# A change to a kernel

A Trainium2 kernel in Tile. Each change is traced through the code before it is run; then its result is given, and at the end why.

## The inputs

From the reference program:

~~~python
kernel_name = 'mk_perceiver_d4_seqx_r4_c9b012'
~~~

The reference program's inputs, by name, type and shape:

~~~text
x: float32 [32, 32, 256]
ctx_768: float32 [32, 257, 192]
L0_xattn_Wq: float32 [256, 256]
L0_xattn_bq: float32 [256]
L0_xattn_Wk: float32 [192, 256]
L0_xattn_bk: float32 [256]
L0_xattn_Wv: float32 [192, 256]
L0_xattn_bv: float32 [256]
L0_xattn_Wo: float32 [256, 256]
L0_xattn_bo: float32 [256]
L0_attn_Wq: float32 [256, 256]
L0_attn_Wk: float32 [256, 256]
L0_attn_Wv: float32 [256, 256]
L0_attn_Wo: float32 [256, 256]
L0_attn_Wqp: float32 [256, 256]
L0_attn_Wkp: float32 [256, 256]
L0_attn_lambda_raw: float32 [16]
L0_ffn_gate_w: float32 [256, 8]
L0_ffn_gate_b: float32 [8]
L0_ffn_w1: float32 [8, 256, 1024]
L0_ffn_b1: float32 [8, 1024]
L0_ffn_w2: float32 [8, 1024, 256]
L0_ffn_b2: float32 [8, 256]
L1_xattn_Wq: float32 [256, 256]
L1_xattn_bq: float32 [256]
L1_xattn_Wk: float32 [192, 256]
L1_xattn_bk: float32 [256]
L1_xattn_Wv: float32 [192, 256]
L1_xattn_bv: float32 [256]
L1_xattn_Wo: float32 [256, 256]
L1_xattn_bo: float32 [256]
L1_attn_w_qkv: float32 [256, 768]
L1_attn_w_out: float32 [256, 256]
L1_attn_b_out: float32 [256]
L1_attn_gamma: float32 [256]
L1_attn_beta: float32 [256]
L1_ffn_gate: float32 [256, 16]
L1_ffn_W1: float32 [16, 256, 512]
L1_ffn_b1: float32 [16, 512]
L1_ffn_W2: float32 [16, 512, 256]
L1_ffn_b2: float32 [16, 256]
L2_xattn_Wq: float32 [256, 512]
L2_xattn_Wk: float32 [192, 512]
L2_xattn_Wv: float32 [192, 512]
L2_xattn_Wo: float32 [512, 256]
L2_xattn_bo: float32 [256]
L2_attn_attention_mask: int32 [4, 512]
L2_attn_ln_attn_g: float32 [256]
L2_attn_ln_attn_b: float32 [256]
L2_attn_Wq: float32 [256, 256]
L2_attn_bq: float32 [256]
L2_attn_Wk: float32 [256, 256]
L2_attn_bk: float32 [256]
L2_attn_Wv: float32 [256, 256]
L2_attn_bv: float32 [256]
L2_attn_ln_conv_g: float32 [256]
L2_attn_ln_conv_b: float32 [256]
L2_attn_conv_w: float32 [256, 64, 4]
L2_attn_conv_b: float32 [256]
L2_attn_ln_boom_g: float32 [256]
L2_attn_ln_boom_b: float32 [256]
L2_attn_Wb: float32 [1024, 256]
L2_attn_bb: float32 [1024]
L2_attn_Wu: float32 [256, 1024]
L2_attn_bu: float32 [256]
L2_ffn_Wr: float32 [256, 8]
L2_ffn_br: float32 [8]
L2_ffn_W1: float32 [8, 256, 256]
L2_ffn_b1: float32 [8, 256]
L2_ffn_W2: float32 [8, 256, 256]
L2_ffn_b2: float32 [8, 256]
L3_xattn_Wq: float32 [256, 256]
L3_xattn_bq: float32 [256]
L3_xattn_Wk: float32 [192, 256]
L3_xattn_bk: float32 [256]
L3_xattn_Wv: float32 [192, 256]
L3_xattn_bv: float32 [256]
L3_attn_Wq: float32 [256, 16, 16]
L3_attn_Wk: float32 [256, 16, 16]
L3_attn_Wv: float32 [256, 16, 16]
L3_attn_Wout: float32 [16, 16, 256]
L3_ffn_qw: float32 [256, 256]
L3_ffn_qb: float32 [256]
L3_ffn_kw: float32 [256, 64]
L3_ffn_kb: float32 [64]
L3_ffn_vw: float32 [256, 64]
L3_ffn_vb: float32 [64]
L3_ffn_ow: float32 [256, 256]
L3_ffn_ob: float32 [256]
L3_ffn_gate_w: float32 [256, 8]
L3_ffn_w1: float32 [8, 256, 512]
L3_ffn_w2: float32 [8, 512, 256]
L3_ffn_norm1_w: float32 [256]
L3_ffn_norm2_w: float32 [256]
~~~

## The kernel

This version passes the check below. Parts that the changes do not touch are left out, as marked.

~~~python
from contextlib import ExitStack
import concourse.bass as bass
import concourse.tile as tile
from concourse import mybir
from concourse.masks import make_identity
from concourse._compat import with_exitstack
F32 = mybir.dt.float32
U32 = mybir.dt.uint32
AF = mybir.ActivationFunctionType
ALU = mybir.AluOpType
AX = mybir.AxisListType
PSUM = bass.MemoryType.PSUM
P = 128
B, S, D = 32, 32, 256
NT = B * S // P
NH = 2
HT = NT // NH
DC = 192
LK = 257
CH = ((0, 86), (86, 86), (172, 85))
CAPACITY = int(1.25 * (B * S) * 2 / 8)
MOST_ROWS = 16 * 384
EPS = 1e-5
CONST_COLS = {"hm16": 8, "hm64": 2, "bd16": 128, "causal": 32, "tri": 128, "stri": 128, "grp": 128, "cnt": 1, "tie8": 64, "tie16": 256}
COLS = [
# ... lines 26 to 31 left out
def _offsets(sizes):
    at, out = 0, {}
    for name, n in sizes:
        out[name] = slice(at, at + n)
        at += n
    return out, at
CONST_AT, N_CONST = _offsets(CONST_COLS.items())
COL_AT, N_COLS = _offsets(COLS)
class Kernel:
    def __init__(self, ctx, tc, a):
        self.tc, self.nc, self.a = tc, tc.nc, a
        self.n = 0
        self.flip = 0
        pool = lambda name, **k: ctx.enter_context(tc.tile_pool(name=name, **k))
        self.const = pool("const", bufs=1)
        self.wts = pool("wts", bufs=2)
        self.act = pool("act", bufs=2)
        self.small = pool("small", bufs=4)
        self.ps_m = pool("ps_m", bufs=2, space=PSUM)
        self.ps_s = pool("ps_s", bufs=2, space=PSUM)
        self.ps_t = pool("ps_t", bufs=2, space=PSUM)
# ... lines 53 to 55 left out
    def t(self, pool, shape, tag, bufs=None):
        self.n += 1
        kw = {} if bufs is None else {"bufs": bufs}
        return pool.tile(list(shape), F32, tag=tag, name=f"{tag}_{self.n}", **kw)
    def tu(self, pool, shape, tag, bufs=None):
        self.n += 1
        return pool.tile(list(shape), U32, tag=tag, name=f"{tag}_{self.n}", bufs=bufs)
    def mm_ps(self):
        return self.t(self.ps_m, [P, 512], "mm")
    def sc_ps(self):
        return self.t(self.ps_s, [P, 2, 512], "sc")
    def tp_ps(self):
        return self.t(self.ps_t, [P, 512], "tp")
    def mm(self, out, lhsT, rhs, start=True, stop=True):
        self.nc.tensor.matmul(out, lhsT, rhs, start=start, stop=stop)
    def copy(self, out, in_):
        self.flip ^= 1
        if self.flip:
            self.nc.vector.tensor_copy(out, in_)
        else:
            self.nc.scalar.copy(out, in_)
    def col(self, name, i):
        s = COL_AT[name].start + i
        return self.cols[:, s : s + 1]
    def cst(self, name):
        return self.consts[:, CONST_AT[name]]
    def load_w(self, ap, tag="w", bufs=8):
        k, n = ap.shape
        w = self.t(self.wts, [P, k // P, n], tag, bufs)
        self.nc.sync.dma_start(w, ap.rearrange("(c p) n -> p c n", p=P))
        return w
    def load_wc(self, ap, tag="w", bufs=8):
        n = ap.shape[1]
        w = self.t(self.wts, [P, 2, n], tag, bufs)
        self.nc.sync.dma_start(w[:, 0, :], ap[0:P, :])
        self.nc.sync.dma_start(w[0:64, 1, :], ap[P:DC, :])
        self.nc.sync.dma_start(w[64:P, 1, :], ap[P:DC, :])
        return w
    def load_row(self, name):
        ap = self.a[name]
        n = ap.shape[-1]
        w = self.t(self.wts, [P, n], "row", 6)
        self.nc.sync.dma_start(w, ap.partition_broadcast(P))
        return w
    def rsqrt(self, var, n, eps, scale=1.0):
        nc = self.nc
        a = self.t(self.small, [P, n], "rs_a")
# ... lines 103 to 112 left out
    def setup(self):
        nc, a = self.nc, self.a
        self.ident = self.t(self.const, [P, P], "ident")
# ... lines 116 to 121 left out
        for i in range(NT):
            xi = self.t(self.const, [P, D], f"x{i}")
            nc.sync.dma_start(xi, a["x"][i * P : (i + 1) * P, :])
            self.x.append(xi)
        self.consts = self.t(self.const, [P, N_CONST], "consts")
        nc.scalar.dma_start(self.consts, a["consts"])
        self.seq = self.t(self.const, [P, 16], "seq")
        nc.vector.reduce_sum(self.seq, self.cst("tie16").rearrange("p (e o) -> p e o", o=16), axis=AX.X)
        self.cols = self.t(self.const, [P, N_COLS], "cols")
        nc.scalar.dma_start(self.cols, a["cols"])
    def clear_places(self):
        z = self.t(self.act, [P, D], "h", 4)
        self.nc.gpsimd.memset(z, 0.0)
        for i in range(MOST_ROWS // (8 * P)):
            self.nc.sync.dma_start(self.xg[i * 8 * P : (i + 1) * 8 * P, :].rearrange("(p j) d -> p j d", j=8), z.unsqueeze(1).to_broadcast([P, 8, D]))
    def load_ctx(self):
        nc, a = self.nc, self.a
        self.ctxA = self.t(self.const, [P, B * LK], "ctxA")
        self.ctxB = self.t(self.const, [P, B // 2 * LK], "ctxB")
        n = 4 * LK
        for g in range(8):
            s = slice(g * n, (g + 1) * n)
            nc.scalar.dma_start(self.ctxA[:, s], a["ctxT"][0:P, s])
            r = slice(64 * (g // 4), 64 * (g // 4) + 64)
            sb = slice(g % 4 * n, (g % 4 + 1) * n)
            nc.scalar.dma_start(self.ctxB[r, sb], a["ctxT"][P:DC, s])
    def transpose_tile(self, src, dst, c0, gb=None):
        nc = self.nc
        tp = self.tp_ps()
        for c in range(2):
            nc.tensor.transpose(tp[:, c * P : (c + 1) * P], src[:, c * P : (c + 1) * P], self.ident)
        if gb is None:
            self.copy(dst[:, :, c0 : c0 + P], tp[:, 0:256].rearrange("p (c t) -> p c t", c=2))
        else:
            for c in range(2):
                nc.vector.tensor_scalar(
                    dst[:, c, c0 : c0 + P], tp[:, c * P : (c + 1) * P], self.col(gb[0], c), self.col(gb[1], c), ALU.mult, ALU.add
                )
    def norm(self, src, dst=None):
        nc = self.nc
        mv = self.t(self.small, [P, HT, 2], "mv")
        for i in range(HT):
            st = self.t(self.small, [P, 6], "st")
            nc.vector.bn_stats(st, src[i])
            nc.vector.bn_aggr(mv[:, i, :], st)
        rstd = self.rsqrt(mv[:, :, 1], HT, EPS)
        out = []
        for i in range(HT):
            h = dst[i] if dst else self.t(self.act, [P, D], "h", 4)
            nc.vector.tensor_scalar(h, src[i], mv[:, i, 0:1], rstd[:, i : i + 1], ALU.subtract, ALU.mult)
            out.append(h)
        return out
    def norm_T(self, src, dst=None, gb=None):
        halves = []
        for hf in range(NH):
            hT = self.t(self.act, [P, 2, 512], "hT", 3)
            s = slice(hf * HT, (hf + 1) * HT)
            for i, h in enumerate(self.norm(src[s], dst[s] if dst else None)):
                self.transpose_tile(h, hT, i * P, gb)
            halves.append(hT)
        return halves
    def project_T(self, dst, hT, w, nc_out, bias=None, func=AF.Identity):
        for f in range(nc_out):
            ps = self.mm_ps()
            for c in range(2):
                self.mm(ps, w[:, c, f * P : (f + 1) * P], hT[:, c, :], c == 0, c == 1)
            if bias is None and func is AF.Identity:
                self.copy(dst[:, f, :], ps)
            elif bias is None:
                self.nc.scalar.activation(dst[:, f, :], ps, func)
            else:
                self.nc.scalar.activation(dst[:, f, :], ps, func, bias=self.col(bias, f))
    def project_out(self, aT, w, n_in):
        ps = self.mm_ps()
        for c in range(n_in):
            self.mm(ps[:, 0:D], aT(c), w[:, c, :], c == 0, c == n_in - 1)
        return ps[:, 0:D]
    def add_row(self, row):
        for i in range(NT):
            self.nc.gpsimd.tensor_tensor(self.x[i], self.x[i], row, ALU.add)
    def kv_keys(self, b):
        r = slice(64 * (b // 16), 64 * (b // 16) + 64)
        return (slice(b * LK, (b + 1) * LK), r, slice(b % 16 * LK, (b % 16 + 1) * LK))
    def keys_T(self, b, w, nf, bias, pool):
        s, r, sb = self.kv_keys(b)
        kt = self.t(pool, [P, nf, LK], "kt", 2)
        for f in range(nf):
            ps = self.mm_ps()
            fs = slice(f * P, (f + 1) * P)
            self.mm(ps[:, 0:LK], w[:, 0, fs], self.ctxA[:, s], True, False)
            self.mm(ps[:, 0:LK], w[r, 1, fs], self.ctxB[r, sb], False, True)
            if bias is not None:
                self.nc.scalar.activation(kt[:, f, :], ps[:, 0:LK], AF.Identity, bias=self.col(bias, f))
            else:
                self.copy(kt[:, f, :], ps[:, 0:LK])
        return kt
    def values(self, b, w, n, row, v):
        nc = self.nc
        s, r, sb = self.kv_keys(b)
        for j, (k0, kn) in enumerate(CH):
            ps = self.mm_ps()
            self.mm(ps[0:kn, 0:n], self.ctxA[:, s.start + k0 : s.start + k0 + kn], w[:, 0, :], True, False)
            self.mm(ps[0:kn, 0:n], self.ctxB[r, sb.start + k0 : sb.start + k0 + kn], w[r, 1, :], False, True)
            if row is not None:
                nc.vector.tensor_tensor(v[0:kn, j, :], ps[0:kn, 0:n], row[0:kn, :], ALU.add)
            else:
                self.copy(v[0:kn, j, :], ps[0:kn, 0:n])
    def zeroed(self, pool, shape, tag):
        out = []
        for i in range(2):
            z = self.t(pool, shape, f"{tag}{i}", 1)
            self.nc.gpsimd.memset(z, 0.0)
            out.append(z)
        return out
    def softmax_row(self, src, p, g, scale, mx, sm):
        self.nc.scalar.activation(p[:, g, :], src, AF.Exp, bias=mx[:, g : g + 1], scale=scale, accum_out=sm[:, g : g + 1])
    def probs_T(self, p, ng, pT):
        for j, (k0, kn) in enumerate(CH):
            tp = self.tp_ps()
            for g in range(ng):
                self.nc.tensor.transpose(tp[0:kn, g * P : (g + 1) * P], p[:, g, k0 : k0 + kn], self.ident)
            self.copy(pT[0:kn, j, :], tp[0:kn, 0 : ng * P])
    def xattn_heads(self, L, heads, clip=None):
        nc, a, tc = self.nc, self.a, self.tc
        hd = 16 if heads == 16 else 64
        nf = heads * hd // P
        hpc = P // hd
        ng = heads * S // P
        scale = heads ** -0.5 if hd == 16 else hd ** -0.5
        mask = self.cst("hm16" if hd == 16 else "hm64")
        biased = hd == 16
        pre = f"L{L}_xattn_"
        one, two = (("w", 8), ("w", 8)) if nf == 2 else (("e1", 2), ("e2", 2))
        wq = self.load_w(a[pre + "Wq"], *one)
        wk = self.load_wc(a[pre + "Wk"], *one)
        wv = self.load_wc(a[pre + "Wv"], *two)
        wo = self.load_w(a[pre + "Wo"], *two)
        bo = self.load_row(pre + "bo")
        bv = self.load_row(pre + "bv") if biased else None
        with ExitStack() as st:
            wk_ = st.enter_context(tc.tile_pool(name=f"xa{L}", bufs=2))
# ... lines 263 to 271 left out
            guard = self.nan_guard(pre, wv, wk_) if clip else None
            def front(b):
                hf, c0 = b // 16, b % 16 * S
                qb = self.t(wk_, [P, nf, hpc, S], "qb", 2)
                nc.gpsimd.tensor_tensor(
                    qb,
                    qT[hf][:, :, c0 : c0 + S].unsqueeze(2).to_broadcast([P, nf, hpc, S]),
                    mask.unsqueeze(1).unsqueeze(3).to_broadcast([P, nf, hpc, S]),
                    ALU.mult,
                )
                kt = self.keys_T(b, wk, nf, pre + "bk" if biased else None, wk_)
                self.values(b, wv, nf * P, bv, vz[b % 2])
                p = self.t(wk_, [P, ng, LK], "p", 2)
                mx = self.t(self.small, [P, 4], "mx")
                sm = self.t(self.small, [P, 4], "sm")
                for gp in range(ng // 2):
                    sc = self.sc_ps()
                    for g2 in range(2):
                        g = 2 * gp + g2
                        if hd == 16:
                            self.mm(sc[:, g2, 0:LK], qb[:, g // 2, g % 2 * 4 : g % 2 * 4 + 4, :], kt[:, g // 2, :])
                        else:
                            for h2 in range(2):
                                self.mm(sc[64 * h2 : 64 * h2 + 64, g2, 0:LK], qb[:, 2 * g + h2, :, :], kt[:, 2 * g + h2, :])
                    gs = slice(2 * gp, 2 * gp + 2)
                    src = sc[:, :, 0:LK]
                    if clip:
                        src = guard["clip"](b, gp, src, clip / scale)
                    nc.vector.reduce_max(mx[:, gs], src, axis=AX.X)
                    nc.vector.tensor_scalar(mx[:, gs], mx[:, gs], -scale, None, ALU.mult)
                    for g2 in range(2):
                        self.softmax_row(src[:, g2, :], p, 2 * gp + g2, scale, mx, sm)
                rs = self.t(self.small, [P, 4], "rs")
                nc.vector.reciprocal(rs[:, 0:ng], sm[:, 0:ng])
                for g in range(ng):
                    nc.vector.tensor_scalar(p[:, g, :], p[:, g, :], rs[:, g : g + 1], None, ALU.mult)
                return p
            def back(b, p):
                hf, c0 = b // 16, b % 16 * S
                v, pT = vz[b % 2], pz[b % 2]
                self.probs_T(p, ng, pT)
                n = hpc * S
                ps = self.mm_ps()
                for f in range(nf):
                    for j in range(3):
                        self.mm(ps[:, f * n : (f + 1) * n], v[:, j, f * P : (f + 1) * P], pT[:, j, f * n : (f + 1) * n], j == 0, j == 2)
                own = self.t(wk_, [P, nf, hpc, S], "own", 2)
                nc.vector.tensor_tensor(
                    own,
                    ps[:, 0 : nf * n].rearrange("p (f h q) -> p f h q", f=nf, h=hpc),
                    mask.unsqueeze(1).unsqueeze(3).to_broadcast([P, nf, hpc, S]),
                    ALU.mult,
                )
                nc.vector.tensor_reduce(qT[hf][:, :, c0 : c0 + S], own.rearrange("p f h q -> p f q h"), AX.X, ALU.add)
            def project(hf):
                for i in range(HT):
                    ps = self.project_out(lambda c: qT[hf][:, c, i * P : (i + 1) * P], wo, nf)
                    xi = self.x[hf * HT + i]
                    nc.vector.tensor_tensor(xi, ps, xi, ALU.add)
            before = None
            for b in range(B):
                p = front(b)
                if before is not None:
                    back(b - 1, before)
                    if b == B // 2 and not guard:
                        project(0)
                before = p
            back(B - 1, before)
            if guard:
                guard["end"](qT)
                project(0)
            project(1)
    def nan_guard(self, pre, wv, pool):
        nc = self.nc
        count = self.t(pool, [P, B * 2], "count", 1)
        meanA = self.t(pool, [P, B], "meanA", 1)
        nc.vector.tensor_reduce(meanA, self.ctxA.rearrange("p (b k) -> p b k", k=LK), AX.X, ALU.add)
        meanB = self.t(pool, [P, B // 2], "meanB", 1)
        nc.vector.tensor_reduce(meanB, self.ctxB.rearrange("p (b k) -> p b k", k=LK), AX.X, ALU.add)
        vmean = self.t(pool, [P, 2, B], "vmean", 1)
        for f in range(2):
            fs = slice(f * P, (f + 1) * P)
            ps = self.sc_ps()
            for hf in range(NH):
                bs, r = slice(hf * 16, hf * 16 + 16), slice(hf * 64, hf * 64 + 64)
                self.mm(ps[:, hf, 0:16], wv[:, 0, fs], meanA[:, bs], True, False)
                self.mm(ps[:, hf, 0:16], wv[r, 1, fs], meanB[r, :], False, True)
                nc.scalar.activation(vmean[:, f, bs], ps[:, hf, 0:16], AF.Identity, bias=self.col(pre + "bv_", f), scale=1.0 / LK)
        def clip(b, gp, src, most):
            junk = self.t(pool, [P, 2, LK], "junk", 1)
            nc.vector.tensor_scalar(junk, src, float("inf"), 0.0, ALU.is_le, ALU.add, accum_out=count[:, 2 * b + gp : 2 * b + gp + 1])
            held = self.t(pool, [P, 2, LK], "held", 2)
            nc.vector.tensor_scalar(held, src, most, -most, ALU.min, ALU.max)
            return held
        def end(aT):
            row = self.t(self.small, [P, 1], "row_n")
            nc.vector.reduce_sum(row, count, axis=AX.X)
            ps = self.mm_ps()
            self.mm(ps[:, 0:1], self.ones, row)
            bad = self.t(self.small, [P, 1], "bad")
            nc.vector.tensor_scalar(bad, ps[:, 0:1], float(B * 16 * S * LK) - 0.5, None, ALU.is_lt)
            for hf in range(NH):
                for f in range(2):
                    nc.vector.copy_predicated(
                        aT[hf][:, f, :].rearrange("p (b q) -> p b q", q=S),
                        bad.bitcast(U32).unsqueeze(2).to_broadcast([P, 16, S]),
                        vmean[:, f, hf * 16 : hf * 16 + 16].unsqueeze(2).to_broadcast([P, 16, S]),
                    )
        return {"clip": clip, "end": end}
    def xattn_one(self):
        nc, a, tc = self.nc, self.a, self.tc
        pre = "L3_xattn_"
        wq, wk, wv = self.load_w(a[pre + "Wq"]), self.load_wc(a[pre + "Wk"]), self.load_wc(a[pre + "Wv"])
        bv = self.load_row(pre + "bv")
        scale = D ** -0.5
        with ExitStack() as st:
            wk_ = st.enter_context(tc.tile_pool(name="xa3", bufs=2))
            vz = [z for n in range(4) for z in self.zeroed(wk_, [P, 3, D], f"v{n}")]
            pz = self.zeroed(wk_, [P, 3, P], "pT")
            hT = self.norm_T(self.x)
            qT = []
            for hf in range(NH):
                q = self.t(wk_, [P, 2, 512], "qT", 2)
                self.project_T(q, hT[hf], wq, 2, pre + "bq")
                qT.append(q)
            def front(i):
                sc = self.sc_ps()
                for b4 in range(4):
                    b = 4 * i + b4
                    kt = self.keys_T(b, wk, 2, pre + "bk", wk_)
                    self.values(b, wv, D, bv, vz[b % 8])
                    c0 = b % 16 * S
                    for f in range(2):
                        self.mm(sc[b4 * S : b4 * S + S, 0, 0:LK], qT[b // 16][:, f, c0 : c0 + S], kt[:, f, :], f == 0, f == 1)
                p = self.t(wk_, [P, 1, LK], "p", 2)
                mx = self.t(self.small, [P, 4], "mx")
                sm = self.t(self.small, [P, 4], "sm")
                nc.vector.reduce_max(mx[:, 0:1], sc[:, 0, 0:LK], axis=AX.X)
                nc.vector.tensor_scalar(mx[:, 0:1], mx[:, 0:1], -scale, None, ALU.mult)
                self.softmax_row(sc[:, 0, 0:LK], p, 0, scale, mx, sm)
                rs = self.t(self.small, [P, 4], "rs")
                nc.vector.reciprocal(rs[:, 0:1], sm[:, 0:1])
                return p, rs
            def back(i, p, rs):
                pT = pz[i % 2]
                self.probs_T(p, 1, pT)
                ps = self.mm_ps()
                for j in range(3):
                    for b4 in range(4):
                        s = slice(b4 * S, b4 * S + S)
                        self.mm(ps[s, 0:D], pT[:, j, s], vz[(4 * i + b4) % 8][:, j, :], j == 0, j == 2)
                nc.vector.scalar_tensor_tensor(self.x[i], ps[:, 0:D], rs[:, 0:1], self.x[i], ALU.mult, ALU.add)
            before = None
            for i in range(NT):
                got = front(i)
                if before is not None:
                    back(i - 1, *before)
                before = got
            back(NT - 1, *before)
    def self_attn(self, pool, hf, parts, hT, wv, bv, soften, wo, end):
        nc = self.nc
        mask = self.cst("hm16").unsqueeze(1).unsqueeze(3).to_broadcast([P, 4, 8, S])
        n = 0
        for i in range(HT):
            ts = slice(i * P, (i + 1) * P)
            v = self.t(pool, [P, D], "sv", 2)
            ps = self.mm_ps()
            for c in range(2):
                self.mm(ps[:, 0:D], hT[:, c, ts], wv[:, c, :], c == 0, c == 1)
            if bv is None:
                self.copy(v, ps[:, 0:D])
            else:
                nc.vector.tensor_tensor(v, ps[:, 0:D], bv, ALU.add)
            sT = self.mm_ps()
            for f in range(2):
# ... lines 447 to 473 left out
            end(hf * HT + i, self.project_out(lambda c: oT[:, c, :], wo, 2))
    def soft_max(self, scale, causal):
        nc = self.nc
        mask = self.cst("causal").unsqueeze(1).to_broadcast([P, 16, S])
        def soften(sc):
            if causal:
                nc.vector.scalar_tensor_tensor(sc, sc, scale, mask, ALU.mult, ALU.add)
            by = 1.0 if causal else scale
            r = self.t(self.small, [P, 16], "sm_r")
            nc.vector.reduce_max(r, sc, axis=AX.X)
            nc.vector.tensor_tensor(sc, sc, r.unsqueeze(2).to_broadcast([P, 16, S]), ALU.subtract)
            nc.scalar.activation(sc, sc, AF.Exp, scale=by)
            nc.vector.reduce_sum(r, sc, axis=AX.X)
            nc.vector.reciprocal(r, r)
            nc.gpsimd.tensor_tensor(sc, sc, r.unsqueeze(2).to_broadcast([P, 16, S]), ALU.mult)
        return soften
    def relu_kernel(self, scale):
        nc = self.nc
        def soften(sc):
            nc.vector.tensor_scalar(sc, sc, 0.0, scale, ALU.max, ALU.mult)
            r = self.t(self.small, [P, 16], "sm_r")
            nc.vector.reduce_sum(r, sc, axis=AX.X)
            nc.vector.tensor_scalar(r, r, 1e-6, None, ALU.add)
            nc.vector.reciprocal(r, r)
            nc.gpsimd.tensor_tensor(sc, sc, r.unsqueeze(2).to_broadcast([P, 16, S]), ALU.mult)
        return soften
    def onto_x(self, i, ps):
        self.nc.vector.tensor_tensor(self.x[i], ps, self.x[i], ALU.add)
    def l0_attn(self):
        nc, a, tc = self.nc, self.a, self.tc
        w = {n: self.load_w(a["L0_attn_" + n]) for n in ("Wq", "Wqp", "Wk", "Wkp", "Wv", "Wo")}
        hT = self.norm_T(self.x)
# ... lines 506 to 508 left out
        with ExitStack() as st:
            pool = st.enter_context(tc.tile_pool(name="sa0", bufs=1))
            W = [P, 2, 512]
            def phases(hf, wt, wp, by, which):
                t = self.t(pool, W, which + "t", 1)
                self.project_T(t, hT[hf], wt, 2)
# ... lines 515 to 547 left out
    def rsqrt_wide(self, pool, ps):
        nc = self.nc
        m = self.t(pool, [P, 512], "rw_m", 1)
        nc.vector.tensor_scalar(m, ps, 1.0 / 16, 1e-6, ALU.mult, ALU.add)
        r = self.t(pool, [P, 512], "rw_r", 2)
        nc.scalar.activation(r, m, AF.Sqrt)
        nc.vector.reciprocal(r, r)
        u = self.t(pool, [P, 512], "rw_u", 1)
        nc.gpsimd.tensor_tensor(u, r, r, ALU.mult)
        nc.vector.scalar_tensor_tensor(u, u, -0.5, m, ALU.mult, ALU.mult)
        nc.vector.scalar_tensor_tensor(r, u, 1.5, r, ALU.add, ALU.mult)
        return r
    def qk_attn(self, pre, names, hT, bq, bk, bv, soften, end):
        a, tc = self.a, self.tc
        w = [self.load_w(a[pre + n]) for n in names]
        with ExitStack() as st:
            pool = st.enter_context(tc.tile_pool(name="sa" + pre, bufs=2))
            for hf in range(NH):
                q = self.t(pool, [P, 2, 512], "q", 2)
                self.project_T(q, hT[hf], w[0], 2, bq)
                k = self.t(pool, [P, 2, 512], "k", 2)
                self.project_T(k, hT[hf], w[1], 2, bk)
                self.self_attn(pool, hf, [(q, k)], hT[hf], w[2], bv, soften, w[3], end)
    def l3_attn(self):
        self.qk_attn("L3_attn_", ("Wq", "Wk", "Wv", "Wout"), self.norm_T(self.x), None, None, None, self.soft_max(0.25, True), self.onto_x)
    def l1_attn(self):
        nc, tc = self.nc, self.tc
        gamma, beta, bo = (self.load_row("L1_attn_" + n) for n in ("gamma", "beta", "b_out"))
        with ExitStack() as st:
            pool = st.enter_context(tc.tile_pool(name="l1a", bufs=1))
            y = [self.t(pool, [P, D], f"y{i}", 1) for i in range(NT)]
            hT = self.norm_T(self.x, y)
            for i in range(NT):
                nc.gpsimd.tensor_tensor(y[i], y[i], bo, ALU.add)
            def end(i, ps):
                nc.vector.tensor_tensor(y[i], ps, y[i], ALU.add)
            self.qk_attn("L1_attn_", ("Wq", "Wk", "Wv", "w_out"), hT, None, None, None, self.relu_kernel(0.25), end)
            for hf in range(NH):
                s = slice(hf * HT, (hf + 1) * HT)
                for yi, xi in zip(self.norm(y[s], y[s]), self.x[s]):
                    nc.gpsimd.tensor_tensor(yi, yi, gamma, ALU.mult)
                    nc.vector.tensor_tensor(yi, yi, beta, ALU.add)
                    nc.vector.tensor_tensor(xi, xi, yi, ALU.add)
    def gates(self, hT, w, E, row=None):
        nc = self.nc
        lg = self.t(self.small, [P, NT, E], "lg", 1)
        for hf in range(NH):
# ... lines 595 to 605 left out
    def top(self, pool, lg, E, k):
        nc = self.nc
        W = [P, NT, E, E]
# ... lines 609 to 617 left out
        before = self.t(self.small, [P, NT, E], "top_n", 1)
        nc.vector.reduce_sum(before, gt, axis=AX.X)
        m = self.t(self.small, [P, NT, E], "top_m", 1)
        nc.vector.tensor_scalar(m, before, k - 0.5, None, ALU.is_lt)
        self.before = before
        return m
    def weights_of(self, lg, m, E, floor=None):
        nc = self.nc
        W = [P, NT, E]
        r = self.t(self.small, [P, NT], "wo_r", 1)
        nc.vector.reduce_max(r, lg, axis=AX.X)
# ... lines 629 to 636 left out
        nc.vector.reduce_sum(r, e, axis=AX.X)
# ... lines 638 to 642 left out
    def moe(self, pool, hT, E, H, w1, w2, b1, func, comb, acc, b2=None):
# ... lines 644 to 656 left out
        def second(e, hf, hid, w):
            for i in range(HT):
                ps = self.mm_ps()
                for m in range(nm):
                    self.mm(ps[:, 0:D], hid[:, m, i * P : (i + 1) * P], w[:, m, :], m == 0, m == nm - 1)
                t = hf * HT + i
                nc.vector.scalar_tensor_tensor(acc[t], ps[:, 0:D], comb[:, t, e : e + 1], acc[t], ALU.mult, ALU.add)
        before = None
# ... lines 665 to 680 left out
    def ranks(self, m, E):
        nc = self.nc
        W = [P, NT, E]
        flat = lambda v: v.rearrange("p t e -> p (t e)")
        ps = self.mm_ps()
# ... lines 686 to 695 left out
    def places(self, pool, rank, comb, E, K, cap):
        nc = self.nc
        W, WK = [P, NT, E], [P, NT, K, E]
        seq = self.seq
        eid = seq[:, 0:E].unsqueeze(1).to_broadcast(W)
        held = self.t(pool, W, "pl_held", 1)
        nc.vector.tensor_scalar(held, rank, cap - 1.0, None, ALU.min)
        at = self.t(pool, W, "pl_at", 1)
# ... lines 704 to 729 left out
        to, of, by = self.places(pool, rank, comb, E, K, cap)
        rows = E * cap
# ... lines 732 to 773 left out
        before = None
# ... lines 775 to 818 left out
    def rest(self, hT, E, H, cap, w1, w2, b1, func, rank, total, comb, acc, b2):
        nc, tc = self.nc, self.tc
        late = self.t(self.small, [P, NT, E], "late", 1)
        nc.vector.scalar_tensor_tensor(late, rank, cap - 0.5, comb, ALU.is_gt, ALU.mult)
        top = self.t(self.small, [P, 1], "most", 1)
        nc.vector.reduce_max(top, total, axis=AX.X)
        flag = self.tu(self.small, [P, 1], "flag", 1)
        nc.vector.tensor_scalar(flag, top, cap + 0.5, None, ALU.is_gt)
        more = nc.values_load(flag[0:1, 0:1], min_val=0, max_val=1, skip_runtime_bounds_check_because="a comparison's result")
        with tc.If(more > 0), tc.tile_pool(name=f"rest{self.n}", bufs=1) as pool:
            self.moe(pool, hT, E, H, w1, w2, b1, func, late, acc, b2)
    def apart(self, group, ins):
        ins = getattr(ins, "ins", ins)
        self.tc.declare_no_dep(ins, group=group, reason="different rows")
        self.tc.add_to_no_dep_group(group, ins)
    def l0_ffn(self):
        a = self.a
        with ExitStack() as st:
            pool = st.enter_context(self.tc.tile_pool(name="f0", bufs=1))
# ... lines 838 to 847 left out
    def l1_ffn(self):
        a = self.a
        with ExitStack() as st:
            pool = st.enter_context(self.tc.tile_pool(name="f1", bufs=1))
            gw = self.load_w(a["L1_ffn_gate"], "gw", 1)
            h = [self.t(pool, [P, D], f"h{i}", 1) for i in range(NT)]
            hT = self.norm_T(self.x, h)
            lg = self.gates(hT, gw, 16)
            m = self.top(pool, lg, 16, 3)
            comb = self.weights_of(lg, m, 16, 1e-12)
            net = (a["L1_ffn_W1"], a["L1_ffn_W2"], "L1_ffn_b1", AF.Relu)
            counts = self.moe_rows(pool, h, 16, 512, 3, 384, *net, m, comb, self.x, a["L1_ffn_b2"])
        self.rest(hT, 16, 512, 384, *net, *counts, comb, self.x, a["L1_ffn_b2"])
    def l2_ffn(self):
        nc, a = self.nc, self.a
        with ExitStack() as st:
            pool = st.enter_context(self.tc.tile_pool(name="f2", bufs=1))
            gw = self.load_w(a["L2_ffn_Wr"], "gw", 1)
            gb = self.load_row("L2_ffn_br")
            hT = self.norm_T(self.x)
            lg = self.gates(hT, gw, 8, gb)
            m = self.top(pool, lg, 8, 2)
            ps = self.mm_ps()
            self.mm(ps[:, 0 : NT * 8], self.cst("grp"), m.rearrange("p t e -> p (t e)"))
            comb = self.t(self.small, [P, NT, 8], "wo_e", 1)
            nc.vector.tensor_scalar(comb, ps[:, 0 : NT * 8].rearrange("p (t e) -> p t e", e=8), 0.5, None, ALU.mult)
            self.moe(pool, hT, 8, 256, a["L2_ffn_W1"], a["L2_ffn_W2"], "L2_ffn_b1", AF.Gelu, comb, self.x, a["L2_ffn_b2"])
    def l2_attn(self):
        nc, a, tc = self.nc, self.a, self.tc
        pre = "L2_attn_"
        wq, wk, wv = (self.load_w(a[pre + n]) for n in ("Wq", "Wk", "Wv"))
        rows = {n: self.load_row(pre + n) for n in ("conv_b", "bq", "bk", "bv", "bu")}
# ... lines 880 to 882 left out
        with ExitStack() as st:
            pool = st.enter_context(tc.tile_pool(name="l2a", bufs=1))
# ... lines 885 to 949 left out
    def rms_half(self, tiles, row):
        nc = self.nc
        ss = self.t(self.small, [P, HT], "rms_s")
        for i, s in enumerate(tiles):
            sq = self.t(self.act, [P, D], "h", 4)
            nc.scalar.activation(sq, s, AF.Square, accum_out=ss[:, i : i + 1])
        r = self.rsqrt(ss, HT, 1e-6, 1.0 / D)
        for i, s in enumerate(tiles):
            nc.vector.scalar_tensor_tensor(s, s, r[:, i : i + 1], row, ALU.mult, ALU.mult)
    def l3_ffn(self):
        nc, a, tc = self.nc, self.a, self.tc
        pre = "L3_ffn_"
        vb, ob, n1, n2 = (self.load_row(pre + n) for n in ("vb", "ob", "norm1_w", "norm2_w"))
        gw = self.load_w(a[pre + "gate_w"], "gw", 1)
        with ExitStack() as st:
            pool = st.enter_context(tc.tile_pool(name="f3", bufs=1))
# ... lines 966 to 969 left out
            def end(i, ps):
                nc.vector.tensor_tensor(src[i], ps, src[i], ALU.add)
# ... lines 972 to 980 left out
            pool = st.enter_context(tc.tile_pool(name="f3m", bufs=1))
            W = [P, NT, 8]
# ... lines 983 to 990 left out
            nc.vector.tensor_scalar(r, r, 1e-6, None, ALU.add)
            nc.vector.reciprocal(r, r)
            nc.vector.tensor_tensor(comb, comb, r.unsqueeze(2).to_broadcast(W), ALU.mult)
            self.moe_rows(pool, src, 8, 512, 2, CAPACITY, a[pre + "w1"], a[pre + "w2"], None, AF.Gelu, m, comb, src)
            for hf in range(NH):
                half = src[hf * HT : (hf + 1) * HT]
                self.rms_half(half, n2)
                for s, x in zip(half, self.x[hf * HT : (hf + 1) * HT]):
                    nc.gpsimd.tensor_tensor(x, x, s, ALU.add)
@with_exitstack
def tile_perceiver(ctx: ExitStack, tc: tile.TileContext, a: dict, out: bass.AP):
    k = Kernel(ctx, tc, a)
    k.setup()
    k.load_ctx()
    k.clear_places()
    k.xattn_heads(0, 16)
    k.l0_attn()
    k.l0_ffn()
    k.xattn_heads(1, 16, clip=1e4)
    k.l1_attn()
    k.l1_ffn()
    k.xattn_heads(2, 8)
    k.l2_attn()
    k.l2_ffn()
    k.xattn_one()
    k.l3_attn()
    k.l3_ffn()
    for i in range(NT):
        tc.nc.sync.dma_start(out[i * P : (i + 1) * P, :], k.x[i])
def _constants():
    import numpy as np
    p = np.arange(P)
    e8, e16 = np.arange(8), np.arange(16)
    same = p[:, None] // S == p[None, :] // S
# ... lines 1025 to 1060 left out
def kernel(**inputs):
    import concourse.bacc as bacc
    from concourse.bass_utils import run_bass_kernel_spmd
    arrays = _layout(inputs)
    nc = bacc.Bacc("TRN2", target_bir_lowering=False, num_devices=1)
    a = {k: nc.dram_tensor(f"in_{k}", v.shape, mybir.dt.from_np(v.dtype), kind="ExternalInput").ap() for k, v in arrays.items()}
    out = nc.dram_tensor("out", (B * S, D), F32, kind="ExternalOutput").ap()
    with tile.TileContext(nc) as tc:
        tile_perceiver(tc, a, out)
    r = run_bass_kernel_spmd(nc, [{f"in_{k}": v for k, v in arrays.items()}], core_ids=[0])
    return r.results[0]["out"].reshape(B, S, D)
~~~

## The check

Each version is built for the chip and then run in the instruction-level simulator with its race detector on. The run must end, and the outputs must be finite and agree with the reference within bounds. A version can fail by a data race, a semaphore race, a deadlock, NaN or inf, wrong values, a read of memory that it has not written, or a refusal by the build. The simulator fills memory that was never written with NaN and refuses most reads of bytes that still belong to an earlier tile. Tile gives a tile its slot at its first write; tiles of one tag take their slots in the order in which the code first writes them, while other ready work may be reordered; a deadlock over slots is found when the kernel is built.

## Change 1, to the kernel above

~~~diff
--- before.py
+++ after.py
@@ -142,9 +142,24 @@
         for g in range(8):
             s = slice(g * n, (g + 1) * n)
             nc.scalar.dma_start(self.ctxA[:, s], a["ctxT"][0:P, s])
-            r = slice(64 * (g // 4), 64 * (g // 4) + 64)
-            sb = slice(g % 4 * n, (g % 4 + 1) * n)
-            nc.scalar.dma_start(self.ctxB[r, sb], a["ctxT"][P:DC, s])
+            rest = a["ctxT"][P:DC, s].rearrange("p (i o k) -> p o i k", o=2, k=LK)
+            for odd in range(2):
+                nc.scalar.dma_start(
+                    self.ctxB[64 * odd : 64 * odd + 64, g * 2 * LK : (g + 1) * 2 * LK].rearrange("p (i k) -> p i k", k=LK), rest[:, odd]
+                )
+    def relate_ctx(self):
+        nc = self.nc
+        self.lastA = self.t(self.const, [P, B], "lastA")
+        self.lastB = self.t(self.const, [P, B // 2], "lastB")
+        self.lastB64 = self.t(self.const, [64, B], "lastB64")
+        for ctx, last, n in ((self.ctxA, self.lastA, 4), (self.ctxB, self.lastB, 2)):
+            v = ctx.rearrange("p (b k) -> p b k", k=LK)
+            nc.vector.tensor_copy(last.unsqueeze(2), v[:, :, LK - 1 : LK])
+            for g in range(8):
+                s = slice(g * n, (g + 1) * n)
+                nc.vector.tensor_tensor(v[:, s, :], v[:, s, :], last[:, s].unsqueeze(2).to_broadcast([P, n, LK]), ALU.subtract)
+        for odd in range(2):
+            nc.sync.dma_start(self.lastB64.rearrange("p (i o) -> p o i", o=2)[:, odd], self.lastB[64 * odd : 64 * odd + 64, :])
     def transpose_tile(self, src, dst, c0, gb=None):
         nc = self.nc
         tp = self.tp_ps()
@@ -200,8 +215,8 @@
         for i in range(NT):
             self.nc.gpsimd.tensor_tensor(self.x[i], self.x[i], row, ALU.add)
     def kv_keys(self, b):
-        r = slice(64 * (b // 16), 64 * (b // 16) + 64)
-        return (slice(b * LK, (b + 1) * LK), r, slice(b % 16 * LK, (b % 16 + 1) * LK))
+        r = slice(64 * (b % 2), 64 * (b % 2) + 64)
+        return (slice(b * LK, (b + 1) * LK), r, slice(b // 2 * LK, (b // 2 + 1) * LK))
     def keys_T(self, b, w, nf, bias, pool):
         s, r, sb = self.kv_keys(b)
         kt = self.t(pool, [P, nf, LK], "kt", 2)
@@ -352,11 +367,12 @@
         for f in range(2):
             fs = slice(f * P, (f + 1) * P)
             ps = self.sc_ps()
-            for hf in range(NH):
-                bs, r = slice(hf * 16, hf * 16 + 16), slice(hf * 64, hf * 64 + 64)
-                self.mm(ps[:, hf, 0:16], wv[:, 0, fs], meanA[:, bs], True, False)
-                self.mm(ps[:, hf, 0:16], wv[r, 1, fs], meanB[r, :], False, True)
-                nc.scalar.activation(vmean[:, f, bs], ps[:, hf, 0:16], AF.Identity, bias=self.col(pre + "bv_", f), scale=1.0 / LK)
+            for odd in range(2):
+                r = slice(odd * 64, odd * 64 + 64)
+                every = lambda v: v.rearrange("p (i o) -> p o i", o=2)[:, odd]
+                self.mm(ps[:, odd, 0:16], wv[:, 0, fs], every(meanA), True, False)
+                self.mm(ps[:, odd, 0:16], wv[r, 1, fs], meanB[r, :], False, True)
+                nc.scalar.activation(every(vmean[:, f, :]), ps[:, odd, 0:16], AF.Identity, bias=self.col(pre + "bv_", f), scale=1.0 / LK)
         def clip(b, gp, src, most):
             junk = self.t(pool, [P, 2, LK], "junk", 1)
             nc.vector.tensor_scalar(junk, src, float("inf"), 0.0, ALU.is_le, ALU.add, accum_out=count[:, 2 * b + gp : 2 * b + gp + 1])
@@ -378,49 +394,254 @@
                         vmean[:, f, hf * 16 : hf * 16 + 16].unsqueeze(2).to_broadcast([P, 16, S]),
                     )
         return {"clip": clip, "end": end}
+    def turned(self, pool, wk, nf, tag):
+        w = self.t(pool, [P, nf, DC], tag, 1)
+        for f in range(nf):
+            fs = slice(f * P, (f + 1) * P)
+            tp = self.tp_ps()
+            self.nc.tensor.transpose(tp[:, 0:P], wk[:, 0, fs], self.ident)
+            self.nc.tensor.transpose(tp[:, P:DC], wk[0:64, 1, fs], self.ident[0:64, 0:64])
+            self.copy(w[:, f, :], tp[:, 0:DC])
+        return w
+    def keys_rows(self, pool, i, bufs=2):
+        nc = self.nc
+        rows = self.t(pool, [P, 2, 2, DC], "rows", bufs)
+        tp = self.tp_ps()
+        for o in range(2):
+            for j in range(2):
+                k0 = (2 * i + o) * LK + j * P
+                nc.tensor.transpose(tp[:, (2 * o + j) * P : (2 * o + j + 1) * P], self.ctxA[:, k0 : k0 + P], self.ident)
+        self.copy(rows[:, :, :, 0:P], tp.rearrange("p (o j d) -> p o j d", o=2, j=2))
+        tp = self.tp_ps()
+        for j in range(2):
+            k0 = i * LK + j * P
+            nc.tensor.transpose(tp[:, j * P : (j + 1) * P], self.ctxB[:, k0 : k0 + P], self.ident)
+        self.copy(rows[:, :, :, P:DC], tp[:, 0:256].rearrange("p (j o d) -> p o j d", j=2, o=2))
+        return rows
+    def shifted(self, out, in_, by):
+        self.flip ^= 1
+        if self.flip:
+            self.nc.vector.tensor_scalar(out, in_, by, None, ALU.add)
+        else:
+            self.nc.scalar.activation(out, in_, AF.Identity, bias=by)
+    def xattn_turned(self):
+        nc, a, tc = self.nc, self.a, self.tc
+        pre = "L2_xattn_"
+        scale = 64 ** -0.5
+        NQ, BQ, TQ = 4, 8, 256
+        wq = self.load_w(a[pre + "Wq"], "e1", 2)
+        wk = self.load_wc(a[pre + "Wk"], "e1", 2)
+        wv = self.load_wc(a[pre + "Wv"], "e2", 2)
+        wo = self.load_w(a[pre + "Wo"], "e2", 2)
+        bo = self.load_row(pre + "bo")
+        with ExitStack() as st:
+            pool = st.enter_context(tc.tile_pool(name="xa2", bufs=2))
+            wkT = self.turned(pool, wk, 4, "wkT")
+            hT = self.norm_T(self.x)
+            self.add_row(bo)
+            def queries(n):
+                q = self.t(pool, [P, 4, TQ], "q", 1)
+                ts = slice(n % 2 * TQ, n % 2 * TQ + TQ)
+                for f in range(4):
+                    if f % 2 == 0:
+                        ps = self.mm_ps()
+                    for c in range(2):
+                        self.mm(ps[:, f % 2 * TQ : f % 2 * TQ + TQ], wq[:, c, f * P : (f + 1) * P], hT[n // 2][:, c, ts], c == 0, c == 1)
+                    if f % 2 == 1:
+                        self.copy(q[:, f - 1 : f + 1, :], ps.rearrange("p (f t) -> p f t", f=2))
+                uA = self.t(pool, [P, BQ, 8, S], "uA", 2)
+                uB = self.t(pool, [P, BQ // 2, 8, S], "uB", 2)
+                for f in range(4):
+                    ps = self.sc_ps()
+                    heads = [slice(64 * e, 64 * e + 64) for e in range(2)]
+                    for e, es in enumerate(heads):
+                        self.mm(ps[:, e, 0:TQ], wkT[es, f, 0:P], q[es, f, :])
+                    for o in range(2):
+                        for e, es in enumerate(heads):
+                            qs = q[es, f, :].rearrange("p (i o s) -> p o i s", o=2, s=S)[:, o]
+                            self.mm(ps[64 * o : 64 * o + 64, e, TQ : TQ + P], wkT[es, f, P:DC], qs)
+                    hs = slice(2 * f, 2 * f + 2)
+                    self.copy(uA[:, :, hs, :].rearrange("p b e s -> p e b s"), ps[:, :, 0:TQ].rearrange("p e (b s) -> p e b s", s=S))
+                    self.copy(uB[:, :, hs, :].rearrange("p b e s -> p e b s"), ps[:, :, TQ : TQ + P].rearrange("p e (b s) -> p e b s", s=S))
+                return uA, uB
+            def front(n, i, uA, uB):
+                b0 = n * BQ + 2 * i
+                scs = [self.sc_ps(), self.sc_ps()]
+                for g in range(2):
+                    gs = slice(4 * g, 4 * g + 4)
+                    for o, sc in enumerate(scs):
+                        self.mm(sc[:, g, 0:LK], uA[:, 2 * i + o, gs, :], self.ctxA[:, (b0 + o) * LK : (b0 + o + 1) * LK], True, False)
+                    for o, sc in enumerate(scs):
+                        r = slice(64 * o, 64 * o + 64)
+                        self.mm(sc[:, g, 0:LK], uB[r, i, gs, :], self.ctxB[r, b0 // 2 * LK : (b0 // 2 + 1) * LK], False, True)
+                out = []
+                for sc in scs:
+                    p = self.t(pool, [P, 2, LK], "p", 4)
+                    mx = self.t(self.small, [P, 2], "mx")
+                    sm = self.t(self.small, [P, 2], "sm")
+                    nc.vector.reduce_max(mx, sc[:, :, 0:LK], axis=AX.X)
+                    nc.vector.tensor_scalar(mx, mx, -scale, None, ALU.mult)
+                    for g in range(2):
+                        self.softmax_row(sc[:, g, 0:LK], p, g, scale, mx, sm)
+                    nc.vector.reciprocal(sm, sm)
+                    for g in range(2):
+                        nc.vector.tensor_scalar(p[:, g, 0:256], p[:, g, 0:256], sm[:, g : g + 1], None, ALU.mult)
+                    out.append(p)
+                return out
+            def back(n, i, uA, uB, ps_):
+                b0 = n * BQ + 2 * i
+                rows = self.keys_rows(pool, b0 // 2)
+                pTs = []
+                for p in ps_:
+                    tp = self.tp_ps()
+                    for j in range(2):
+                        for g in range(2):
+                            nc.tensor.transpose(tp[:, (2 * j + g) * P : (2 * j + g + 1) * P], p[:, g, j * P : (j + 1) * P], self.ident)
+                    pT = self.t(pool, [P, 2, 256], "pT", 2)
+                    self.copy(pT, tp.rearrange("p (j t) -> p j t", j=2))
+                    pTs.append(pT)
+                ps = self.mm_ps()
+                for o, pT in enumerate(pTs):
+                    for j in range(2):
+                        self.mm(ps[:, o * 256 : o * 256 + 256], rows[:, o, j, 0:P], pT[:, j, :], j == 0, j == 1)
+                psB = self.mm_ps()
+                for j in range(2):
+                    for o, pT in enumerate(pTs):
+                        self.mm(psB[64 * o : 64 * o + 64, 0:256], rows[:, o, j, P:DC], pT[:, j, :], j == 0, j == 1)
+                flat = lambda v: v.rearrange("p h s -> p (h s)")
+                for o in range(2):
+                    self.shifted(flat(uA[:, 2 * i + o]), ps[:, o * 256 : o * 256 + 256], self.lastA[:, b0 + o : b0 + o + 1])
+                self.shifted(flat(uB[:, i]), psB[:, 0:256], self.lastB[:, b0 // 2 : b0 // 2 + 1])
+            def values(n, uA, uB):
+                ps = self.sc_ps()
+                for f in range(4):
+                    for o in range(2):
+                        r = slice(64 * o, 64 * o + 64)
+                        for e in range(2):
+                            h = 2 * f + e
+                            out = ps[64 * e : 64 * e + 64, o, f * P : (f + 1) * P]
+                            self.mm(out, wv[:, 0, h * 64 : h * 64 + 64], uA.rearrange("p (i o) h s -> p o i h s", o=2)[:, o, :, h, :], True, False)
+                    for o in range(2):
+                        r = slice(64 * o, 64 * o + 64)
+                        for e in range(2):
+                            h = 2 * f + e
+                            out = ps[64 * e : 64 * e + 64, o, f * P : (f + 1) * P]
+                            self.mm(out, wv[r, 1, h * 64 : h * 64 + 64], uB[r, :, h, :], False, True)
+                oT = self.t(pool, [P, 4, TQ], "oT", 1)
+                for o in range(2):
+                    self.copy(
+                        oT.rearrange("p f (i o s) -> p o f i s", o=2, s=S)[:, o], ps[:, o, :].rearrange("p (f i s) -> p f i s", f=4, s=S)
+                    )
+                for t in range(2):
+                    self.onto_x(2 * n + t, self.project_out(lambda c: oT[:, c, t * P : (t + 1) * P], wo, 4))
+            before = None
+            for n in range(NQ):
+                u = queries(n)
+                for i in range(BQ // 2):
+                    p = front(n, i, *u)
+                    if before is not None:
+                        back(*before)
+                        if i == 0:
+                            values(n - 1, *before[2:4])
+                    before = (n, i, *u, p)
+            back(*before)
+            values(NQ - 1, *before[2:4])
     def xattn_one(self):
         nc, a, tc = self.nc, self.a, self.tc
         pre = "L3_xattn_"
         wq, wk, wv = self.load_w(a[pre + "Wq"]), self.load_wc(a[pre + "Wk"]), self.load_wc(a[pre + "Wv"])
         bv = self.load_row(pre + "bv")
         scale = D ** -0.5
+        every = lambda v, o: v.rearrange("p (i o) -> p o i", o=2)[:, o]
         with ExitStack() as st:
-            wk_ = st.enter_context(tc.tile_pool(name="xa3", bufs=2))
-            vz = [z for n in range(4) for z in self.zeroed(wk_, [P, 3, D], f"v{n}")]
-            pz = self.zeroed(wk_, [P, 3, P], "pT")
+            pool = st.enter_context(tc.tile_pool(name="xa3", bufs=2))
+            wkT = self.turned(pool, wk, 2, "wkT")
+            kb = self.t(pool, [P, 2, B], "kb", 1)
+            for f in range(2):
+                fs = slice(f * P, (f + 1) * P)
+                ps = self.sc_ps()
+                for o in range(2):
+                    r = slice(64 * o, 64 * o + 64)
+                    self.mm(ps[:, o, 0:16], wk[:, 0, fs], every(self.lastA, o), True, False)
+                    self.mm(ps[:, o, 0:16], wk[r, 1, fs], self.lastB[r, :], False, True)
+                nc.scalar.activation(kb[:, f, :].rearrange("p (i o) -> p o i", o=2), ps[:, :, 0:16], AF.Identity, bias=self.col(pre + "bk", f))
             hT = self.norm_T(self.x)
-            qT = []
+            self.add_row(bv)
+            uA = self.t(pool, [P, NT * P], "uA", 1)
+            uB = self.t(pool, [P, NT * P], "uB", 1)
+            nc.gpsimd.memset(uB, 0.0)
+            lastS = self.mm_ps()
             for hf in range(NH):
-                q = self.t(wk_, [P, 2, 512], "qT", 2)
+                q = self.t(pool, [P, 2, 512], "q", 2)
                 self.project_T(q, hT[hf], wq, 2, pre + "bq")
-                qT.append(q)
+                ts = slice(hf * 512, hf * 512 + 512)
+                ps = self.sc_ps()
+                for c in range(2):
+                    self.mm(ps[:, 0, :], wkT[:, c, 0:P], q[:, c, :], c == 0, c == 1)
+                for c in range(2):
+                    for o in range(2):
+                        qs = q[:, c, :].rearrange("p (i o s) -> p o i s", o=2, s=S)[:, o]
+                        self.mm(ps[64 * o : 64 * o + 64, 1, 0:256], wkT[:, c, P:DC], qs, c == 0, c == 1)
+                self.copy(uA[:, ts], ps[:, 0, :])
+                for o in range(2):
+                    r = slice(64 * o, 64 * o + 64)
+                    self.copy(uB[r, ts].rearrange("p (i o s) -> p o i s", o=2, s=S)[:, o], ps[r, 1, 0:256].rearrange("p (i s) -> p i s", s=S))
+                for i in range(HT):
+                    for b4 in range(4):
+                        b = hf * 16 + 4 * i + b4
+                        for f in range(2):
+                            self.mm(
+                                lastS[b4 * S : b4 * S + S, hf * HT + i : hf * HT + i + 1],
+                                q[:, f, i * P + b4 * S : i * P + b4 * S + S], kb[:, f, b : b + 1], f == 0, f == 1,
+                            )
+            last = self.t(pool, [P, NT], "last", 1)
+            nc.vector.tensor_copy(last, lastS[:, 0:NT])
             def front(i):
                 sc = self.sc_ps()
-                for b4 in range(4):
-                    b = 4 * i + b4
-                    kt = self.keys_T(b, wk, 2, pre + "bk", wk_)
-                    self.values(b, wv, D, bv, vz[b % 8])
-                    c0 = b % 16 * S
-                    for f in range(2):
-                        self.mm(sc[b4 * S : b4 * S + S, 0, 0:LK], qT[b // 16][:, f, c0 : c0 + S], kt[:, f, :], f == 0, f == 1)
-                p = self.t(wk_, [P, 1, LK], "p", 2)
-                mx = self.t(self.small, [P, 4], "mx")
-                sm = self.t(self.small, [P, 4], "sm")
+                for k in range(2):
+                    for b4 in range(4):
+                        b = 4 * i + b4
+                        u, ctx, c = ((uA, self.ctxA, b), (uB, self.ctxB, b // 2))[k]
+                        self.mm(sc[b4 * S : b4 * S + S, 0, 0:LK], u[:, b * S : b * S + S], ctx[:, c * LK : (c + 1) * LK], k == 0, k == 1)
+                rows = [self.keys_rows(pool, 2 * i + k, 4) for k in range(2)]
+                p = self.t(pool, [P, 1, LK], "p", 2)
+                mx = self.t(self.small, [P, 2], "mx")
+                sm = self.t(self.small, [P, 2], "sm")
+                s = last[:, i : i + 1]
                 nc.vector.reduce_max(mx[:, 0:1], sc[:, 0, 0:LK], axis=AX.X)
-                nc.vector.tensor_scalar(mx[:, 0:1], mx[:, 0:1], -scale, None, ALU.mult)
+                nc.vector.tensor_scalar(mx[:, 0:1], mx[:, 0:1], s, -scale, ALU.add, ALU.mult)
+                nc.vector.scalar_tensor_tensor(mx[:, 0:1], s, scale, mx[:, 0:1], ALU.mult, ALU.add)
                 self.softmax_row(sc[:, 0, 0:LK], p, 0, scale, mx, sm)
-                rs = self.t(self.small, [P, 4], "rs")
-                nc.vector.reciprocal(rs[:, 0:1], sm[:, 0:1])
-                return p, rs
-            def back(i, p, rs):
-                pT = pz[i % 2]
-                self.probs_T(p, 1, pT)
+                nc.vector.reciprocal(sm[:, 0:1], sm[:, 0:1])
+                return p, sm, rows
+            def back(i, p, sm, rows):
+                tp = self.tp_ps()
+                for j in range(2):
+                    nc.tensor.transpose(tp[:, j * P : (j + 1) * P], p[:, 0, j * P : (j + 1) * P], self.ident)
+                pT = self.t(pool, [P, 2, P], "pT", 2)
+                self.copy(pT, tp[:, 0:256].rearrange("p (j t) -> p j t", j=2))
                 ps = self.mm_ps()
-                for j in range(3):
+                for j in range(2):
                     for b4 in range(4):
                         s = slice(b4 * S, b4 * S + S)
-                        self.mm(ps[s, 0:D], pT[:, j, s], vz[(4 * i + b4) % 8][:, j, :], j == 0, j == 2)
-                nc.vector.scalar_tensor_tensor(self.x[i], ps[:, 0:D], rs[:, 0:1], self.x[i], ALU.mult, ALU.add)
+                        self.mm(ps[s, 0:DC], pT[:, j, s], rows[b4 // 2][:, b4 % 2, j, :], j == 0, j == 1)
+                w = self.t(pool, [P, DC], "w", 2)
+                nc.vector.tensor_scalar(w, ps[:, 0:DC], sm[:, 0:1], None, ALU.mult)
+                tp = self.tp_ps()
+                nc.tensor.transpose(tp[:, 0:P], w[:, 0:P], self.ident)
+                nc.tensor.transpose(tp[0:64, P : 2 * P], w[:, P:DC], self.ident)
+                wT = self.t(pool, [P, 2, P], "wT", 2)
+                for c, (n, shift) in enumerate(((P, self.lastA), (64, self.lastB64))):
+                    nc.vector.tensor_tensor(
+                        wT[0:n, c, :].rearrange("p (b s) -> p b s", s=S),
+                        tp[0:n, c * P : (c + 1) * P].rearrange("p (b s) -> p b s", s=S),
+                        shift[0:n, 4 * i : 4 * i + 4].unsqueeze(2).to_broadcast([n, 4, S]),
+                        ALU.add,
+                    )
+                ps = self.mm_ps()
+                self.mm(ps[:, 0:D], wT[:, 0, :], wv[:, 0, :], True, False)
+                self.mm(ps[:, 0:D], wT[0:64, 1, :], wv[0:64, 1, :], False, True)
+                self.onto_x(i, ps[:, 0:D])
             before = None
             for i in range(NT):
                 got = front(i)
@@ -1009,7 +1230,8 @@
     k.xattn_heads(1, 16, clip=1e4)
     k.l1_attn()
     k.l1_ffn()
-    k.xattn_heads(2, 8)
+    k.relate_ctx()
+    k.xattn_turned()
     k.l2_attn()
     k.l2_ffn()
     k.xattn_one()
~~~

### Trace

1. The diff in order.
 - `load_ctx`: `ctxB` now holds even batches on partitions 0-63 and odd ones on 64-127, at column block b//2.
 - `relate_ctx`: new const tiles `lastA`, `lastB`, `lastB64`; subtracts the last key in place from `ctxA` and `ctxB`.
 - `kv_keys`: indices follow the new layout.
 - `nan_guard`: parity loop over `meanA`, `meanB`, `vmean`, on two PSUM banks.
 - `turned`, `keys_rows`, `shifted`: helpers; tags `wkT`, `rows`, `tp`.
 - `xattn_turned`: pool `xa2`, tags q, uA, uB, p, pT, rows, oT; PSUM mm, sc, tp.
 - `xattn_one`: rewritten with kb, uA, uB, last, w, wT; `vz` and `pz` are gone.
 - Driver: `relate_ctx` and `xattn_turned` replace `xattn_heads(2, 8)`.

2. Loading. For g=0, `rest` views 1028 columns as i=2, o=2, k=257. odd=1 takes batches 1 and 3 and writes partitions 64-127, columns 0..513. g=7 writes columns 3598..4111, the end of 16*257=4112. `kv_keys(31)` gives r=64..127 and block 15, which is batch 31. `load_wc` puts rows 128-191 of the weight on both halves, so `w[r, 1, fs]` starts where `ctxB[r, sb]` starts. Layers 0 and 1 read correct data.

3. `nan_guard`. `meanB[r, :]` for odd=1 has batches 1,3,...,31. `every(meanA)` takes columns 1,3,...,31, also 16. The write goes to `every(vmean[:, f, :])`, so both parities fill all 32 columns. The parities use banks 0 and 1 of `ps`. The reader indexes `vmean` by batch as before. Consistent.

4. `relate_ctx`. Does the subtraction destroy a last key before it is saved? `tensor_copy(last.unsqueeze(2), ...)` comes first in the code and Tile tracks the dependency on `ctx`; the subtrahend comes from `last`. Groups cover 8*4=32 and 8*2=16 column blocks. Both SBUF inputs start at partition 0. The call comes after layer 1, the last user of absolute context. `lastB64` receives 16 elements per partition at step 2 from partitions 0-63, then from 64-127; together 32 columns, all written. Is the step-2 last dimension legal? The Trainium skill's DMA page says it lowers to one descriptor per element: slow, not wrong. 1024 elements per DMA stays far below 65,535 per engine. That page also says transfers under 512 B do a read-modify-write; the bytes of the two DMAs are disjoint and belong to one tile, and whether anything more is enforced is not shown. A small doubt remains.

5. `turned`. `wk[0:64, 1, fs]` is [64,128] with identity [64,64], output [128,64] in `tp[:, 128:192]`. 192 columns are copied and 192 written. L2 has f=0..3, L3 f=0..1.

6. `keys_rows`. For i=15, o=1, j=1, k0=31*257+128=8095 and ends at 8223, below 8224. Columns of the `ctxB` transpose are (j, o, d), matching the rearrange. All of `rows` is written. Key 256 is omitted; after `relate_ctx` its context is exactly zero, so its product is zero, while its probability still enters `sm` because `softmax_row` spans 257.

7. `queries`. f=0 and f=1 share one mm bank at columns 0:256 and 256:512; group 0 has stopped before group 1 starts. The skill's PSUM page says a start clears bits, not data, so columns 0:256 survive. In the sc tile, head e=0 (rows 0-63) writes only bank 0 and e=1 (rows 64-127) only bank 1. Could two row tiles hit one bank, which that page warns about? The second loop, columns 256:384, again uses bank e for row group e. No clash. `qs` is [64,4,32], 128 columns, equal to the output's 128. `uB` partition half o then holds batches 2i+o at index i.

8. `front`. n=0,i=0: b0=0; n=3,i=3: b0=30. `uA[:, 2*i+o, gs, :]` has 128 columns. Each bank g of each sc tile has one open group. The K=64 additions for o=0 and o=1 go to different sc tiles. Both sc slots are taken, and softmax frees them without needing any third one. No cycle.

9. `back`. pT columns are g*128+h4*32+s = h*32+s, matching flat `uA`. In `ps`, o=0 closes before o=1. In `psB`, with j outer, two groups are open together: partitions 0-63 and 64-127, different quadrants, hence separate zero regions. The write into `uA[:, 2*i+o]` replaces what `front(n, i)` has read, and the code places that front earlier. `lastA` column b0+o and `lastB` column b0//2 restore the offset, since normalised probabilities sum to one.

10. `values`. Per f, four groups are open: bank o by partition half e. First halves use K=128; second halves use rows 64o into bank o only. The next f starts after all four stop. 4*128=512 columns are written on all partitions before the copy to `oT`. Token column (2i+o)*32+s agrees with `onto_x(2*n+t)`. `values(0)` runs after `back(0,3)`, in n=1,i=0.

11. Slots. Is `uA` short? `queries(2)` needs the slot of `uA` n=0, released by `values(0)`, which stands in n=1. `p`: 2 from the new front and 2 pending, 4 slots. `rows`: 2 in L2; in L3 2+2=4. `e1` and `e2` hold two [P,1024] tiles each, as before. `xa2` totals about 53 KiB against roughly 50 KiB for the printed tags of the old layer; a full total cannot be formed from the printed lines.

12. `xattn_one` set-up. `kb` is Wk·last+bk over 32 batches. `lastS` is held while `project_T` also uses mm. Its first write follows half 0's projections, so it takes a freed slot; half 1's two projection tiles pass one after the other through the other slot. That makes progress. 4*4 groups of one column per half fill columns 0-7 in all four quadrants; closed groups keep their data when a later start clears bits. `memset(uB, 0.0)` covers 1024 columns before the half-partition copies, so the unused parity is zero and K=128 against both `ctxB` halves picks one batch.

13. `xattn_one` loop. `mx` becomes -(max+s)*scale + s*scale; any rounding difference cancels between `p` and `sm`. Scalar pointer plus immediate is a [P,1] and an fp32 immediate, both described as legal scalars. i=7: batches 28-31, `rows[b4//2][:, b4%2]` maps 4i+b4. `wT[0:64, 1]` adds `lastB64[0:64, 28:32]`; the matmul reads only partitions 0-63 there, so the unwritten half is never read. `add_row(bv)` follows `norm_T` and supplies the value bias once.

14. New reads of PSUM: one PSUM input per vector instruction throughout; GpSimd gets only SBUF (`memset`, `add_row`). Outputs to SBUF are fp32.

15. Weighing: no order, index or bank fault was met. The riskiest new access is the pair of concurrent row groups in `queries`, closed by `ps[:, e, 0:TQ]` and `ps[..., e, TQ : TQ + P]` tying each row group to its own bank. Remaining doubt lies with the step-2 destination of `lastB64` and the unseen space total. The forecast is that it passes.

Verdict before the run: it passes the check (chance of passing: 83 in 100).

### Result

The version passed the check. It also gave the right result on a Trainium2 chip.

## Why change 1 passed

A near version deadlocked:

~~~text
DeadlockException: Deadlock detected!
Tile e1_4259_19292 (needed by I-19293, InstDMACopy from kernel.py::85) is waiting for a slot of tag 'e1' of pool 'wts' (bufs=2); all of that tag's slots are held by e1_4236_19203, e1_4246_19238.
Tile e2_4260_19294 (needed by I-19295, InstDMACopy from kernel.py::85) is waiting for a slot of tag 'e2' of pool 'wts' (bufs=2); all of that tag's slots are held by e2_4237_19205, e2_4247_19240.
[cut]
~~~

From that version to this one:

~~~diff
--- before.py
+++ after.py
@@ -404,7 +404,7 @@
             self.copy(w[:, f, :], tp[:, 0:DC])
         return w
-    def keys_rows(self, pool, i):
-        nc = self.nc
-        rows = self.t(pool, [P, 2, 2, DC], "rows", 2)
+    def keys_rows(self, pool, i, bufs=2):
+        nc = self.nc
+        rows = self.t(pool, [P, 2, 2, DC], "rows", bufs)
         tp = self.tp_ps()
         for o in range(2):
@@ -604,5 +604,5 @@
                         u, ctx, c = ((uA, self.ctxA, b), (uB, self.ctxB, b // 2))[k]
                         self.mm(sc[b4 * S : b4 * S + S, 0, 0:LK], u[:, b * S : b * S + S], ctx[:, c * LK : (c + 1) * LK], k == 0, k == 1)
-                rows = [self.keys_rows(pool, 2 * i + k) for k in range(2)]
+                rows = [self.keys_rows(pool, 2 * i + k, 4) for k in range(2)]
                 p = self.t(pool, [P, 1, LK], "p", 2)
                 mx = self.t(self.small, [P, 2], "mx")
~~~

The easiest place to break is the tag `rows` in the new `xattn_one`. There `front(i)` makes two `rows` tiles that only `back(i, ...)` reads, and the loop writes `front(i + 1)` before `back(i, ...)`. Four tiles are therefore live. The call `self.keys_rows(pool, 2 * i + k, 4)` provides four slots.

With the near version's 2, the first `rows` tile of `front(1)` waits for `back(0)`. Its `keys_rows` has already filled two `tp` tiles whose copies into `rows` cannot run, and `ps_t` has `bufs=2`. `back(0)` needs a later `tp` tile to transpose `p` before its matmuls can release the old rows. Tiles of one tag are first written in code order, so the cycle closes.

The printed part of the message names only `e1` and `e2` of pool `wts`, waiting at a load. Those are likely later expert weights loaded ahead and stuck behind this cycle; the text is cut and never names `rows` or `tp`. The differing lines change only the `rows` count, which ties them to the deadlock. The deciding rule, order within a tag, is the stated check's; the counts come from the code.

In `xattn_turned`, `keys_rows` stands inside `back` and its tile is used there, so the default of 2 suffices.

The trace in hindsight. The forecast was right. Step 11 decided it with "in L3 2+2=4", the correct live count, but it did not follow the `tp` slots that make a smaller count fatal.

One false phrase, in step 11: "roughly 50 KiB for the printed tags of the old layer". The printed `kt`, `qb`, `p` and `own` give 8224+2048+4112+2048 = 16432 bytes, about 16 KiB. The rest stands in left-out lines, so that comparison was partly a guess. The 53 KiB for `xa2` recounts correctly at 54304 bytes.

The pass settles the space doubt, and the pass with the correct chip run removes the doubt over the step-2 `lastB64` destination for this kernel.

To carry over. When a software-pipelined loop moves a tile's production into `front` and its last read into `back`, count the tiles of that tag live across both. Then check whether the stalled producer also holds slots, here `tp`, that `back` needs.
